# A change to a kernel

A Trainium2 kernel in raw Bass. Each change is traced through the code before it is run; then its result is given, and at the end why.

## The inputs

From the reference program:

~~~python
kernel_name = 'mk_decoder_postln_d1_seqx_r2_d645f7'
~~~

The reference program's inputs, by name, type and shape:

~~~text
x: float32 [32, 100, 512]
ctx_1024: float32 [32, 722, 512]
L0_attn_Wq: float32 [512, 512]
L0_attn_Wk: float32 [512, 512]
L0_attn_Wv: float32 [512, 512]
L0_attn_Wo: float32 [512, 512]
L0_attn_bo: float32 [512]
L0_attn_w: float32 [16]
L0_attn_v: float32 [16]
L0_xattn_Wq: float32 [512, 512]
L0_xattn_bq: float32 [512]
L0_xattn_Wk: float32 [512, 512]
L0_xattn_bk: float32 [512]
L0_xattn_Wv: float32 [512, 512]
L0_xattn_bv: float32 [512]
L0_xattn_Wo: float32 [512, 512]
L0_xattn_bo: float32 [512]
L0_ffn_w_gate: int32 [1536, 512]
L0_ffn_w_up: int32 [1536, 512]
L0_ffn_w_down: int32 [512, 1536]
~~~

## The kernel

This version passes the check below. Parts that the changes do not touch are left out, as marked.

~~~python
from contextlib import ExitStack
import math
import concourse.bass as bass
from concourse import mybir
B, T, S, D, H = 32, 100, 722, 512, 16
HD = D // H
F = 1536
P = 128
KD = D // P
KF = F // P
N = B * T
GT = 640
NG = N // GT
TT = GT // P
HALF = GT // 2
HALF_P = P // 2
QUADS = H // 4
# ... lines 18 to 20 left out
ISQ = float(HD) ** -0.5
EXACT = 4096.0
MASK = 2.0 ** 100
# ... lines 24 to 27 left out
I32 = mybir.dt.int32
# ... lines 29 to 35 left out
def wait_apart(eng, sem, value, passed):
    wait(eng, sem, value)
    eng.sem_inc(passed, 1)
def later(g):
    return not isinstance(g, int) or g > 0
def col(base, width):
    return slice(base, base + width) if isinstance(base, int) else bass.ds(base, width)
def products(pe, out, terms, chunks, lhs, rhs):
    last = None
    for k in range(chunks):
        for n, (a, b) in enumerate(terms):
            last = pe.matmul(out, lhs(a, k), rhs(b, k),
                             start=(k == 0 and n == 0), stop=(k == chunks - 1 and n == len(terms) - 1))
    return last
SPLIT = ((0, 0), (0, 1), (1, 0))
class Split:
    def __init__(self, sb, name, shape):
        self.parts = [sb(name + "_high", shape, F32R), sb(name + "_low", shape, F32R)]
    def __getitem__(self, part):
        return self.parts[part]
def split_weights(raws, targets, staging, sem_loaded, sem_high, sem_low, present=0):
    every = range(len(raws))
    def loaded(n):
        return 16 * ((n - present) // 2 + 1) if n >= present else 0
    def load(sp, which=every):
        for n in which:
            wait(sp, sem_high, KD * (n - 1))
            wait(sp, sem_low, KD * (n - 1))
            sp.dma_start(staging[n % 2], raws[n]).then_inc(sem_loaded[n % 2], 16)
    def high(act, which=every, chunks=range(KD)):
        for n in which:
            for k in chunks:
                wait(act, sem_loaded[n % 2], loaded(n))
                act.activation(targets[n][0][:, k, :], staging[n % 2][:, k, :], ACT.Copy).then_inc(sem_high, 1)
    def low(dve, which=every, chunks=range(KD)):
        for n in which:
            for k in chunks:
                wait(dve, sem_high, KD * n + k + 1)
                wait(dve, sem_loaded[n % 2], loaded(n))
# ... lines 75 to 81 stand in the diff
    UNITS = 2 * HALVES + TT
    TOTAL = NG * UNITS
    BEFORE = 11
    V_RING = 3
    V_UNIT = (8, 9, 18, 19, 20)
    RING = 3
    EXTRA = 80
    HH = H // 2
    BLOCKS = P // 32
    MOVES = BLOCKS * (BLOCKS - 1) // 2
    QU = KD * 2
    TURN_AFTER = {0: 0, 2: 1, 3: 2, 5: 3, 6: 4}
    LAST_UNITS = 28
    with ExitStack() as ctx, ExitStack() as of_attention, ExitStack() as of_units, ExitStack() as of_outputs:
        def sb(name, shape, dt=F32):
            return of_attention.enter_context(nc.sbuf_tensor("A_" + name, shape, dt))
        def right(held, name, shape, dt=F32):
            return held.enter_context(nc.sbuf_tensor(name, shape, dt, side="right"))
        def unit_sb(name, shape, dt=F32):
            return right(of_units, "A_" + name, shape, dt)
        def out_sb(name, shape, dt=F32):
            return right(of_outputs, "C_" + name, shape, dt)
        def psum(name):
            return ctx.enter_context(nc.psum_tensor("A_" + name, [P, 512], F32))
        staging = [right(ctx, f"wstage{i}", [P, KD, D]) for i in range(2)]
        ident = cross_w("ident", [P, P], F32)
        minus_half = cross_w("minus_half", [P, 1], F32)
        largest = cross_w("biggest1", [P, 1], F32), cross_w("biggest_all", [P, 1], F32), cross_w("inexact", [P, 1], I32)
        W = [Split(unit_sb, n, [P, KD, D]) for n in ("wq", "wk", "wv")]
        wv_raw = unit_sb("wv_raw", [P, KD, D])
        xraw = unit_sb("xraw", [P, KD, GT])
# ... lines 113 to 120 stand in the diff
        turned = sb("turned", [P, BLOCKS, H, 32])
        pT = [wv_raw[:, :, :].rearrange("p k n -> p (k n)").rearrange("p (a h r) -> p a h r", a=BLOCKS, r=32),
              sb("pT", [P, BLOCKS, H, 32])]
        neg_max = sb("neg_max", [T, 2, H])
        rowsum, inv = sb("rowsum", [T, 2, HH]), sb("inv", [T, 2, HH])
        oo = [sb(f"o{i}", [P, QUADS, T]) for i in range(2)]
        qk = [sb(n, [P, KD, RING * HALF + EXTRA]) for n in "qk"]
        ps_s = ctx.enter_context(nc.psum_tensor("A_ps_s", [P, 4, 512], F32))
        ps_t, ps_o = psum("ps_t"), psum("ps_o")
        ps_a = [psum(f"ps_a{i}") for i in range(2)]
        ps_u = [*ps_a, ps_t]
        first_loaded = [sem("A_first_loaded0"), sem("A_first_loaded1")]
        x_loaded, x_high, x_low = sem("A_x_loaded"), sem("A_x_high"), sem("A_x_low")
        first_high, first_low = sem("A_first_high"), sem("A_first_low")
        wq_loaded = [sem(f"A_wq_loaded{m}") for m in range(KD)]
# ... lines 136 to 142 stand in the diff
        s_done, rel_done, max_done = (sem("A_" + n) for n in ("s_done", "rel_done", "max_done"))
        exp_done, inv_done, norm_done = (sem("A_" + n) for n in ("exp_done", "inv_done", "norm_done"))
        turn_done, pv_done, o_done = (sem("A_" + n) for n in ("turn_done", "pv_done", "o_done"))
# ... lines 146 to 152 stand in the diff
            return r // KD, r % KD, h
        def units_before(s):
            return min(TOTAL, BEFORE + -(-TOTAL * s // B))
        def slot(s, i):
            first, last = units_before(s), units_before(s + 1)
            return range(min(first + i, last), min(first + i + 1, last) if i < 3 else last)
        def in_ring(t):
            return t // HALF % RING * HALF + t % HALF
        def scored_before(n):
            return -(-(n - RING + 1) * HALF // T)
        def beyond(n):
            first = n * HALF // T * T
# ... lines 165 to 188 left out
        ints = [out_sb(f"ints{j}", [P, F], I32) for j in range(3)]
        cross = [Split(cross_w, n, [P, KD, D]) for n in ("cross_wk", "cross_wv")]
        ctx_at = nc.sbuf_base
        ctx0 = Split(lambda n, shape, dt: nc.alloc_sbuf_tensor_at(n, shape, dt, offset=ctx_at + (n[-3:] == "low") * 4 * KD * S),
# ... lines 193 to 212 left out
        with nc.Block() as block:
            c_load, c_high, c_low = split_weights([r.rearrange("(k p) n -> p k n", p=P) for r in raws], norm_w + cross,
                                                  [t[:, :, :] for t in staging], w_loaded_c, w_high_c, w_low_c, present=2)
            @block.sync
            def _(sp):
                x_cols = xT.rearrange("(k p) t -> p k t", p=P)
                o_tiled = o_d.rearrange("(m p) t -> p m t", p=P)
# ... lines 220 to 224 left out
                def store_unit(u):
                    g, r = divmod(u, UNITS)
                    if r in V_UNIT:
                        n = TT * g + V_UNIT.index(r)
                        sp.wait_ge(unit_out, u + 1)
                        sp.dma_start(v_d[col(n * P, P), :], v_out[n % V_RING]).then_inc(v_stored[n % V_RING], 16)
                def load_v(b):
# ... lines 232 to 234 left out
                    sp.dma_start(vs[b % 3][:, :], v_d[col(b * T, T), :]).then_inc(v_loaded[b % 3], 16)
# ... lines 236 to 248 left out
                def load_o(g):
                    wait(sp, o_low, TT * g)
                    sp.dma_start(oraw[:, :, :], o_d.rearrange("(k p) t -> p k t", p=P)[:, :, col(g * GT, GT)])\
# ... lines 252 to 256 left out
                def store(g):
                    sp.wait_ge(x1_done, TT * (g + 1))
                    sp.dma_start(x1_d[col(g * GT, GT), :].rearrange("(i p) n -> p i n", p=P), x1[:, :, :])\
                      .then_inc(x1_stored, 16)
                def store_q(g):
                    for m in range(KD):
                        sp.wait_ge(qf_done, QU * g + 2 * (m + 1))
                        sp.dma_start(cq_d.rearrange("(m p) t -> p m t", p=P)[:, m, col(g * GT, GT)],
                                     qo[:, m, :]).then_inc(q_stored, 16)
                def load_ints(g):
                    for j, w in enumerate((w_gate, w_up, w_down)):
                        wait(sp, biggest_done, 3 * (g - 1) + j + 1)
                        if j < 2:
                            src, dst = w[col(g * P, P), :], ints[j][:, :]
                        else:
                            src = w[col(g * (KF // KD * P), KF // KD * P), :].rearrange("(a p) n -> p a n", p=P)
# ... lines 273 to 278 stand in the diff
                        for m in range(KD):
                            sp.dma_start(staging[0][:, :, m * P:(m + 1) * P],
# ... lines 281 to 290 stand in the diff
                                 next_w[0][col(m * P, P), :].rearrange("(j d) n -> d j n", j=4)).then_inc(next_loaded, 16)
                def first_outputs(i):
                    sp.dma_start(oraw[:, :, i * P:(i + 1) * P],
                                 o_d.rearrange("(k p) t -> p k t", p=P)[:, :, i * P:(i + 1) * P]).then_inc(o_loaded, 16)
                def first_x(i):
                    sp.dma_start(xb[:, i, :], x[i * P:(i + 1) * P, :]).then_inc(xb_loaded, 16)
                stored = 0
                for s in range(B + 3):
                    while stored < units_before(s):
                        store_unit(stored)
                        stored += 1
                    if 1 <= s < B + 1:
# ... lines 303 to 321 left out
                    if s == LAST_UNITS + 3:
                        sp.dma_start(bo_b[:, :], bo.rearrange("(a n) -> a n", a=1).broadcast_to([P, D]))\
                          .then_inc(b_loaded, 16)
                        sp.dma_start(bq_c[:, :], bq).then_inc(b_loaded, 16)
# ... lines 326 to 343 left out
                    store(g + 1)
                    if g + 3 < NG:
                        load_o(g + 3)
                    store_q(g)
                    if g + 1 < KD:
                        load_ints(g + 1)
                    if g == 2:
                        sp.wait_ge(w_low_c, 4 * KD)
                        for k in range(KD):
                            sp.dma_start(ctx0_raw[k], ctxT.rearrange("b (k p) t -> b p k t", p=P)[0, :, k, :])\
                              .then_inc(ctx0_loaded, 16)
                sp.wait_ge(x1_stored, 16 * NG)
# ... lines 356 to 364 stand in the diff
                    if k == 0:
                        wait(pool, unit_done, UNITS * (g - 1))
                        pool.wait_ge(x_loaded, 16 * g)
                    pool.tensor_copy(xs[g % 2][0][:, k, :], xraw[:, k, :]).then_inc(x_high, 1)
                    pool.wait_ge(x_high, 2 + KD * (g - 1) + k)
                    pool.tensor_tensor(xs[g % 2][1][:, k, :], xraw[:, k, :], xs[g % 2][0][:, k, :].bitcast(F32),
                                       ALU.subtract).then_inc(x_low, 1)
                def normalise(b, half):
                    pool.wait_ge(inv_done, 2 * b + half + 1)
                    part = e[b % 2][0:T, HH * half:HH * (half + 1), 0:T]
                    pool.tensor_tensor(part, part, inv[:, half, :].unsqueeze(2).broadcast_to([T, HH, T]), ALU.mult)\
                        .then_inc(norm_done, 1)
# ... lines 377 to 385 left out
                def add_bias(g, i):
                    if i == 0:
                        pool.wait_ge(xb_loaded, 16 * (g + TT))
                    pool.tensor_tensor(xb[:, i, :], xb[:, i, :], bo_b[:, :], ALU.add).then_inc(xb_done, 1)
                pool.memset(minus_half[:, :], -0.5).then_inc(consts, 1)
                for tile in e:
                    pool.memset(tile[:, :, :], 0.0).then_inc(cleared, 1)
                pool.memset(pT[1][:, :, :, :], 0.0).then_inc(cleared, 1)
                second = slice(HALF, GT)
                pool.wait_ge(first_loaded[1], 16)
                pool.wait_ge(w_low, KD)
                pool.tensor_copy(xs[0][0][:, :, second], xraw[:, :, second]).then_inc(x_high, 1)
# ... lines 398 to 409 stand in the diff
                for s in range(1, B + 2):
                    if s >= 2:
                        copy_diagonal(s - 2, splits)
                    if s <= B:
                        normalise(s - 1, 0)
                        normalise(s - 1, 1)
                    for g in range(2, NG):
                        if 0 <= s - (6 * g - 8) < KD:
                            split_x(g, s - (6 * g - 8))
                            splits += 1
                pool.wait_ge(b_loaded, 32)
                for g in range(NG):
# ... lines 422 to 432 left out
                    pool.wait_ge(ctx0_high, k + 1)
                    pool.tensor_tensor(ctx0[1][:, k, :], ctx0_raw[k], ctx0[0][:, k, :].bitcast(F32), ALU.subtract)\
                        .then_inc(ctx0_low, 1)
                pool.wait_ge(ctx0_low, KD)
            @block.scalar
            def _(act):
                def high_w(n, k):
                    if n == 0:
                        act.wait_ge(wq_loaded[k], 16)
                        tile = slice(k * P, (k + 1) * P)
                        act.activation(W[0][0][:, :, tile], staging[0][:, :, tile], ACT.Copy).then_inc(w_high, 1)
                        return
# ... lines 445 to 457 stand in the diff
                    if r in V_UNIT:
                        n = TT * g + V_UNIT.index(r)
                        wait(act, v_stored[n % V_RING], 16 * (n // V_RING))
                        act.activation(v_out[n % V_RING], ps_u[u % 3][:, 0:D], ACT.Copy).then_inc(unit_out, 1)
                        return
                    which, m, h = block_of(r)
                    half = 2 * g + h
                    wait(act, s_done, scored_before(half))
                    first = half % RING * HALF
                    if beyond(half):
                        act.activation(qk[which][:, m, RING * HALF:RING * HALF + beyond(half)],
                                       ps_u[u % 3][:, 0:beyond(half)], ACT.Copy)
                    act.activation(qk[which][:, m, first:first + HALF], ps_u[u % 3][:, 0:HALF], ACT.Copy).then_inc(unit_out, 1)
                def exps(b, half):
                    act.wait_ge(max_done, 2 * b + half + 1)
                    wait(act, inv_done, 2 * (b - 1) + half + 1)
                    for i in range(HH):
                        h = HH * half + i
                        head = e[b % 2][0:T, h, 0:T]
                        act.activation(head, head, ACT.Exp, bias=neg_max[:, b % 2, h:h + 1],
                                       accum_out=rowsum[:, half, i:i + 1]).then_inc(exp_done, 1)
                def take_result(b):
                    act.wait_ge(pv_done, b + 1)
                    wait(act, o_stored[b % 2], 16 * (b // 2))
                    act.activation(oo[b % 2][:, :, :], ps_o[:, :].rearrange("p (m t) -> p m t", m=QUADS)[:, :, 0:T],
# ... lines 483 to 485 left out
                    act.wait_ge(o_loaded, 16 * (g + TT))
                    wait(act, y_done, TT * (g - 1) + i + 1)
                    act.activation(os[0][:, :, cols], oraw[:, :, cols], ACT.Copy).then_inc(o_high, 1)
                def high_x1(g, i):
                    n = TT * g + i
                    act.wait_ge(tx_done, n + 1)
                    wait(act, q_done, QU * g)
                    act.activation(x1s[0][:, :, i * P:(i + 1) * P],
                                   ps_tx[n % 2].rearrange("p (k c) -> p k c", k=KD), ACT.Copy).then_inc(th_done, 1)
                act.wait_ge(first_loaded[0], 16)
                for k in range(KD):
# ... lines 497 to 510 stand in the diff
                        if 0 <= c < B and i < 2:
                            exps(c, i)
                        for u in slot(s, i):
                            take_unit(u)
                        if b >= 0 and i == 2:
                            take_result(b)
                    if s == B - 2:
                        act.wait_ge(a_freed, 1)
                        act.wait_ge(next_loaded, 80)
                        c_high(act, [0], range(2))
                    if s == B - 1:
# ... lines 522 to 543 left out
            @block.vector
            def _(dve):
                def low_w(n):
                    for k in range(KD):
                        dve.wait_ge(w_high, KD * n + k + 1)
                        if n == 0:
                            dve.wait_ge(wq_loaded[k], 16)
                            tile = slice(k * P, (k + 1) * P)
                            dve.tensor_tensor(W[0][1][:, :, tile], staging[0][:, :, tile],
                                              W[0][0][:, :, tile].bitcast(F32), ALU.subtract).then_inc(w_low, 1)
                            continue
                        raw = (staging[1], wv_raw)[n - 1]
# ... lines 556 to 585 stand in the diff
                    dve.scalar_tensor_tensor(
                        e[b % 2][0:T, :, 0:T].rearrange("p (a m) t -> p a m t", a=4),
                        ps_s[0:T, :, 0:QT].rearrange("p a (m t) -> p a m t", t=T), FLOOR,
                        rhat[:, :, :].rearrange("p (a m) t -> p a m t", a=4), ALU.max, ALU.mult).then_inc(rel_done, 1)
                def maximum(b, half):
                    heads = slice(HH * half, HH * (half + 1))
                    dve.wait_ge(rel_done, b + 1)
                    wait(dve, exp_done, H * (b - 2) + HH * (half + 1))
                    dve.tensor_reduce(neg_max[:, b % 2, heads], e[b % 2][0:T, heads, 0:T], AX.X, ALU.max, negate=True)\
                       .then_inc(max_done, 1)
                def invert_sums(b, half):
                    dve.wait_ge(exp_done, H * b + HH * (half + 1))
                    wait(dve, norm_done, 2 * (b - 1) + half + 1)
                    dve.reciprocal(inv[:, half, :], rowsum[:, half, :]).then_inc(inv_done, 1)
# ... lines 600 to 612 left out
                def normalise(n):
# ... lines 614 to 618 left out
                    dve.tensor_scalar(x1[:, n % TT, :], r[n % 2][:, :], mv[n % 2][:, 0:1], rstd[n % 2][:, 0:1],
                                      ALU.subtract, ALU.mult).then_inc(x1_done, 1)
                def norm_tile(g, i):
# ... lines 622 to 626 left out
                    dve.tensor_tensor(r[s][:, :], ps_y[s][:, :], xb[:, i, :], ALU.add).then_inc(r_done, 1)
                    dve.wait_ge(r_done, n + 1)
                    dve.bn_stats(stats[s][:, :], r[s][:, :]).then_inc(stat_done, 1)
                    wait_apart(dve, stat_done, n + 1, passed)
                    dve.bn_aggr(mv[s][:, :], stats[s][:, :]).then_inc(mv_done, 1)
                    dve.wait_ge(mv_done, n + 1)
                    dve.tensor_scalar(var_eps[s][:, :], mv[s][:, 1:2], EPS, None, ALU.add).then_inc(eps_done, 1)
# ... lines 634 to 656 left out
                def scale_q(g):
                    for u in range(QU):
                        n = QU * g + u
                        dve.wait_ge(q_done, n + 1)
                        if u == 0:
                            wait(dve, q_stored, 64 * g)
                        dve.tensor_scalar(qo[:, u // 2, u % 2 * HALF:(u % 2 + 1) * HALF], ps_q[u % 4][:, 0:HALF],
                                          bq_c[:, u // 2:u // 2 + 1], ISQ, ALU.add, ALU.mult).then_inc(qf_done, 1)
                        if u in TURN_AFTER and g + 2 < NG:
                            low_o(g + 2, TURN_AFTER[u])
                        if u in (1, 4, 7) and g < KD:
                            look_at_ints(g, u // 3)
                dve.wait_ge(first_loaded[0], 16)
                for k in range(KD):
# ... lines 671 to 684 stand in the diff
                    if c < B:
                        scale(c)
                    if s == B + 1:
                        dve.wait_ge(a_freed, 1)
                        dve.wait_ge(next_loaded, 80)
                        c_low(dve, [0], range(2))
                    if b >= 0:
                        invert_sums(b, 1)
                    if s == B + 1:
                        c_low(dve, [0], range(2, KD))
                    for half in range(2):
                        if c < B:
# ... lines 697 to 717 left out
            def _(pe):
                def unit(u):
# ... lines 720 to 728 left out
                    if r in V_UNIT:
                        i = V_UNIT.index(r)
                        pe.wait_ge(w_low, 3 * KD)
# ... lines 732 to 736 left out
                    pe.wait_ge(w_low, KD * which + m + 1 if which == 0 else 2 * KD)
# ... lines 738 to 740 left out
                def scores(b):
# ... lines 742 to 744 left out
                    for m in range(QUADS):
                        for j in range(4):
                            r = slice(HD * j, HD * (j + 1))
                            last = pe.matmul(ps_s[0:T, j, m * T:(m + 1) * T], qk[0][r, m, first:first + T], qk[1][r, m, first:first + T],
                                             start=True, stop=True, tile_position=(HD * j, 0))
                    last.then_inc(s_done, 1)
                def weighted_sum(b):
# ... lines 752 to 755 left out
                    for bank in range(QUADS):
                        for m in range(4):
                            c = (4 * m + bank) * HD
                            last = pe.matmul(ps_o[HD * m:HD * (m + 1), bank * P:(bank + 1) * P], vs[b % 3][:, c:c + HD],
                                             pT[b % 2][0:T, :, 4 * bank + m, :], start=True, stop=True, tile_position=(0, HD * m))
                    last.then_inc(pv_done, 1)
# ... lines 762 to 768 left out
                def transpose_x1(g, i):
# ... lines 770 to 772 left out
                    for k in range(KD):
                        last = pe.transpose(ps_tx[n % 2][:, k * P:(k + 1) * P], x1[:, i, k * P:(k + 1) * P],
                                            ident[:, :])
                    last.then_inc(tx_done, 1)
# ... lines 777 to 780 left out
                        wait(pe, qf_done, n - 3)
                        products(pe, ps_q[u % 4][:, 0:HALF], SPLIT, KD,
                                 lambda a, k: norm_w[1][a][:, k, m * P:(m + 1) * P],
                                 lambda b, k: x1s[b][:, k, h * HALF:(h + 1) * HALF]).then_inc(q_done, 1)
                def between(s, i):
                    if s == B + 1 and i > 1:
                        if i == 2:
                            pe.wait_ge(w_low_c, KD)
                        project_o(0, i - 2)
                    elif i < 3:
                        wait(pe, unit_out, TOTAL)
                        pe.matmul(ps_a[i % 2][0:T, 0:QT], ident[0:T, 0:T], rhat[:, 0:4, :].rearrange("p m t -> p (m t)"),
# ... lines 793 to 799 stand in the diff
                            unit(u)
                        if i == (0 if s > LAST_UNITS else 2) and s < B:
                            scores(s)
                        if s > LAST_UNITS:
                            between(s, i)
                        if i == 1 and s >= 3:
                            weighted_sum(s - 3)
                project_o(0, 2)
                weighted_sum(B - 1)
                for i in range(3, TT):
                    project_o(0, i)
                pe.wait_ge(rel_done, B)
# ... lines 812 to 821 left out
def phase_cross_and_feed_forward(nc, sem, passed, ctxT, cq_d, held, bk, bv, o_d, x1_d, wo, bo, w_gate, w_up, w_down, biggest, out):
# ... lines 823 to 828 left out
    PAIRS = H // 2
    KU = 2 * QUADS
# ... lines 831 to 847 left out
    RESULT_AT = {1: QUADS * B - 2, 5: QUADS * B - 1}
    TURNED_FREE = {5: QUADS * B - 2, 16: QUADS * B - 1}
    FC = F // KD
    CONVERT_AT = {0: (2,), 1: (3,), 2: (4,), 9: (5,), 11: (6,), 13: (7,), 15: (8,), 17: (9,), 19: (10,), 21: (11,)}
    with ExitStack() as ctx:
        W, ident, minus_half, biggest1, biggest_all, inexact, ctx0, q_stored = held
# ... lines 854 to 856 left out
        class Region:
            def __init__(self, start, end):
                self.at, self.end = start, end
            def __call__(self, name, shape, dt=F32):
                held = nc.alloc_sbuf_tensor_at(name, shape, dt, offset=self.at)
                self.at += -(-4 * math.prod(shape[1:]) // 32) * 32
                assert self.at <= self.end
                return held
# ... lines 865 to 876 left out
        ks = rest("D_keys", [P, QUADS, S])
        qraw = rest("D_qraw", [P, QUADS, T])
        qs = rest("D_queries", [P, QUADS, BLOCKS, 32])
# ... lines 880 to 884 left out
        oo = [rest(f"D_o{i}", [P, QUADS, T]) for i in range(2)]
# ... lines 886 to 918 left out
        w_int, w_f32, w_f32r = weights("w_int", I32), weights("w_f32", F32), weights("w_f32r", F32R)
        with ExitStack() as of_attention:
            ps_s = of_attention.enter_context(nc.psum_tensor("D_ps_s", [P, 4 * PARTS * BANK_HALF], F32))
        of_head = ps_s[:, :].rearrange("p (h a c) -> p h a c", h=4, a=PARTS)
        def psum(name):
            return ctx.enter_context(nc.psum_tensor(name, [P, 512], F32))
# ... lines 925 to 929 left out
        b_loaded, consts = sem("D_b_loaded"), sem("D_consts")
# ... lines 931 to 940 left out
        moved = [sem(f"D_moved{m}") for m in range(QUADS)]
# ... lines 942 to 945 left out
        def moved_count(quad):
            return 16 * BLOCKS * BLOCKS * (quad // QUADS + 1)
        def moved_sem(quad):
            return moved[quad % QUADS]
# ... lines 950 to 962 left out
        for b in range(B):
# ... lines 964 to 968 left out
            for m in range(QUADS):
                sum_at[PAIRS * b + 2 * m + SUM_AFTER] = QUADS * b + m
# ... lines 971 to 977 left out
        turn, unit_count, before = {}, {}, []
# ... lines 979 to 1040 left out
        with nc.Block() as block:
            @block.sync
            def _(sp):
                c_rows = ctxT.rearrange("b (k p) t -> b p k t", p=P)
                o_rows = o_d.rearrange("(m p) t -> p m t", p=P)
                q_rows = cq_d.rearrange("(m p) t -> p m t", p=P)
# ... lines 1047 to 1058 left out
                def load_q(b):
                    wait(sp, q_done, QUADS * b)
                    sp.dma_start(qraw[:, :, :], q_rows[:, :, col(b * T, T)]).then_inc(q_loaded, 16)
                def store(b):
                    sp.wait_ge(o_done, QUADS * (b + 1))
# ... lines 1064 to 1072 left out
                eo_rows = o_d.rearrange("(k p) t -> p k t", p=P)
# ... lines 1074 to 1077 left out
                def load_x1(g, i):
                    if i % 2 == 0 or later(g) or i > 1:
                        wait(sp, sum_done["a"], TT * g + i - (0 if i == 0 else 1))
                    src = x1_d.rearrange("(t p) n -> t p n", p=P)
                    n = TT * g + i
                    sp.dma_start(x1b[i % 2][:, :], src[n] if isinstance(n, int) else
                                 src[bass.ds(n, 1)].rearrange("a p n -> (a p) n")).then_inc(x1_loaded[i % 2], 16)
                def store_out(g, i):
                    n = TT * g + i
                    sp.wait_ge(normed["b"], n + 1)
                    dst = out.rearrange("(t p) n -> t p n", p=P)
                    sp.dma_start(dst[n] if isinstance(n, int) else
                                 dst[bass.ds(n, 1)].rearrange("a p n -> (a p) n"), y[i % 2][:, :])\
# ... lines 1091 to 1111 left out
                for b in range(B - 1):
                    load_q(b + 1)
                    if b > 0:
                        move(QUADS * b - 1)
# ... lines 1116 to 1118 left out
                    move(QUADS * b)
# ... lines 1120 to 1125 left out
                    move(QUADS * b + 1)
# ... lines 1127 to 1129 left out
                    move(QUADS * b + 2)
                last = QUADS * B - 1
                move(last - 4)
                sp.dma_start(bo_b[:, :], bo.rearrange("(a n) -> a n", a=1).broadcast_to([P, D])).then_inc(bo_loaded, 16)
                for i in range(TT):
                    sp.dma_start(first_x1[i][:, :], x1_d[col(i * P, P), :]).then_inc(x1_loaded[i % 2], 16)
                move(last - 3)
                store(B - 2)
                move(last - 2)
# ... lines 1139 to 1141 left out
                move(last - 1)
# ... lines 1143 to 1145 left out
                move(last)
# ... lines 1147 to 1167 left out
            def _(pool):
                def normalise_first(s):
                    pool.wait_ge(inv_done, 2 * s + 1)
                    head = e[s % 2][:, 0, 0:S]
                    pool.tensor_scalar(head, head, inv[:, 2 * (s % 2):2 * (s % 2) + 1], None, ALU.mult)\
                        .then_inc(norm_done[0], 1)
                def block_queries(b, m):
                    pool.wait_ge(q_loaded, 16 * (b + 1))
                    wait(pool, s_done, QUADS * (b - 1) + m + 1)
                    pool.tensor_copy(qs[:, m, :, 0:QB], qraw[:, m, :].rearrange("p (a q) -> p a q", a=BLOCKS))\
                        .then_inc(q_done, 1)
                def split_piece(b, k):
                    if k == 0:
                        wait(pool, u_done, max((unit_count[i] for i in unit_count if i[1] == b - 2), default=0))
                    wait_apart(pool, c_loaded[k % 2], 32 * (b - 1) + 16 * (k // 2) + 16, passed)
# ... lines 1183 to 1196 left out
                last = QUADS * B - 1
                def add_bias(g, i):
# ... lines 1199 to 1203 left out
                    pool.tensor_tensor(rows, rows, bo_b[:, :], ALU.add).then_inc(x1b_done, 1)
# ... lines 1205 to 1233 left out
                for i in range(2):
                    pool.memset(fourth[i][:, :], 0.0).then_inc(consts, 1)
                    pool.memset(e[i][:, :, S:ST * P], 0.0).then_inc(consts, 1)
                    pool.memset(vs[i][:, ST - 1, :], 0.0).then_inc(consts, 1)
                pool.memset(qs[:, :, :, :], 0.0).then_inc(consts, 1)
                pool.wait_ge(consts, 8)
                pool.wait_ge(all_max, 1)
                pool.partition_all_reduce(biggest_all[:, :], biggest1[:, :], P, bass.bass_isa.ReduceOp.max)\
# ... lines 1242 to 1273 left out
            def _(act):
                def take_keys(b, u):
                    m, (first, end) = u // 2, HALVES[u % 2]
                    act.wait_ge(u_done, unit_count["k", b, u])
                    wait(act, s_done, QUADS * (b - 1) + m + 1)
                    act.activation(ks[:, m, first:end], bank("k", b, u)[:, 0:end - first], ACT.Identity,
                                   bias=bk_c[:, m:m + 1]).then_inc(k_done, 1)
                def take_values(b, i):
                    rows = P if i < ST - 1 else LAST
                    act.wait_ge(u_done, unit_count["v", b, i])
                    if i == 0:
                        wait(act, pv_done, QUADS * (b - 1))
# ... lines 1286 to 1292 left out
                def exps(n):
                    act.wait_ge(max_done, 2 * (n // 2) + 2)
                    wait(act, turn_done, 2 * (n // 2) - 2)
                    act.activation(e[n // 2 % 2][:, n % 2, 0:PARTS * PART].rearrange("p (a c) -> p a c", a=PARTS),
                                   parts_of(n), ACT.Exp, bias=neg_max[:, n % 4:n % 4 + 1],
# ... lines 1298 to 1313 left out
                act.wait_ge(consts, 8)
# ... lines 1315 to 1344 left out
                def silu_and_high(g, convert):
                    def high(u):
                        c, h = unit(u)
                        if not later(g) and u == 0:
                            act.wait_ge(s_done, QUADS * B)
                            act.wait_ge(pv_done, QUADS * (B - 1))
# ... lines 1351 to 1409 left out
            def _(dve):
# ... lines 1411 to 1415 left out
                def inverse(n):
                    dve.wait_ge(exp_done, n + 1)
                    wait(dve, norm_done[n % 2], n // 2 - 1)
                    dve.reciprocal(inv[:, n % 4:n % 4 + 1], rowsum[:, n % 4:n % 4 + 1]).then_inc(inv_done, 1)
# ... lines 1420 to 1427 left out
                def take_result(quad):
                    b, m = quad // QUADS, quad % QUADS
# ... lines 1430 to 1432 left out
                    dve.tensor_scalar(oo[b % 2][:, m, :], bank("o", quad, 0)[:, 0:T], bv_c[:, m:m + 1], None, ALU.add)\
# ... lines 1434 to 1436 left out
                dve.memset(of_head[:, :, PARTS - 1, PART - 1:PART], FAR).then_inc(consts, 1)
                dve.wait_ge(b_loaded, 32)
                dve.wait_ge(consts, 8)
# ... lines 1440 to 1456 left out
                def add_and_stats(name, n, add):
                    wait(dve, normed[name], n)
                    add(r[name][:, :]).then_inc(sum_done[name], 1)
                    dve.wait_ge(sum_done[name], n + 1)
                    dve.bn_stats(stats[name][:, :], r[name][:, :]).then_inc(stat_done[name], 1)
                    wait_apart(dve, stat_done[name], n + 1, passed)
                    dve.bn_aggr(mv[name][:, :], stats[name][:, :]).then_inc(mv_done[name], 1)
                    dve.wait_ge(mv_done[name], n + 1)
                    dve.tensor_scalar(var_eps[name][:, :], mv[name][:, 1:2], EPS, None, ALU.add)\
                       .then_inc(eps_done[name], 1)
                def normalise(name, n, dst):
                    dve.wait_ge(rstd_done[name], n + 1)
                    dve.tensor_scalar(dst, r[name][:, :], mv[name][:, 0:1], rstd[name][:, 0:1],
                                      ALU.subtract, ALU.mult).then_inc(normed[name], 1)
                def second_sum(g, i):
# ... lines 1472 to 1474 left out
                    add_and_stats("a", n, lambda dst: dve.tensor_tensor(dst, ps_y[:, :], x1_rows(g, i), ALU.add))
                def third_sum(g, i, down=ps_d):
                    n = TT * g + i
                    dve.wait_ge(d_done, n + 1)
                    add_and_stats("b", n, lambda dst: dve.scalar_tensor_tensor(
                        dst, down[:, :], FSCALE, x2[:, i, :], ALU.mult, ALU.add))
# ... lines 1481 to 1498 left out
                def gate(g):
                    for u in range(HU):
# ... lines 1501 to 1503 left out
                        dve.scalar_tensor_tensor(gated[u % 2][:, :], ps_u[u % 2][:, 0:HALF], FSCALE, gated[u % 2][:, :],
                                                 ALU.mult, ALU.mult).then_inc(h_done, 1)
# ... lines 1506 to 1553 left out
            def _(pe):
# ... lines 1555 to 1575 left out
                def scores(quad):
                    b, m = quad // QUADS, quad % QUADS
                    if quad == 0:
                        pe.wait_ge(consts, 8)
# ... lines 1580 to 1598 left out
                def weighted_sum(quad):
                    b, m = quad // QUADS, quad % QUADS
# ... lines 1601 to 1605 left out
                    for i in range(ST):
                        values = fourth[of_four(b)[0] % 2] if is_fourth(b) and i == ST - 1 else vs[b % 2][:, i, :]
                        for j in range(4):
                            c = m * P + j * HD
                            last = pe.matmul(out[HD * j:HD * (j + 1), 0:T], values[:, c:c + HD],
                                             pT[quad % 2][:, :, j, 32 * i:32 * i + QB],
                                             start=(i == 0), stop=(i == ST - 1), tile_position=(0, HD * j))
                    last.then_inc(pv_done, 1)
                last = QUADS * B - 1
# ... lines 1615 to 1627 left out
                def transpose_x2(g, i):
# ... lines 1629 to 1631 left out
                    for k in range(KD):
                        last = pe.transpose(ps_t[i % 2][:, k * P:(k + 1) * P], x2[:, i, k * P:(k + 1) * P],
                                            ident[:, :])
                    last.then_inc(t_done, 1)
                def feed_forward(w, view):
                    both = ((0, 0), (0, 1))
                    def gate_and_up(g):
                        for u in range(HU):
# ... lines 1640 to 1648 left out
                            for ps, which in ((ps_g, 0), (ps_u, 1)):
                                last = products(pe, ps[u % 2][:, 0:HALF], both, KD,
                                                lambda a, k: place(w, 2 * (c // 3) + which)[:, k, c % 3 * P:(c % 3 + 1) * P],
                                                lambda a, k: view(acts[a][:, k, h * HALF:(h + 1) * HALF]))
                            last.then_inc(gu_done, 1)
# ... lines 1654 to 1657 left out
                    def down(g, i, out=ps_d):
                        n = TT * g + i
                        if not later(g) and i == 0:
                            pe.wait_ge(int_done, PIECES)
                            pe.wait_ge(o_done, QUADS * B)
# ... lines 1663 to 1681 left out
                    weighted_sum(last - 2)
# ... lines 1683 to 1703 left out
                scores(last)
                weighted_sum(last - 3)
                project_o(0, 2)
                pe.wait_ge(flagged, 1)
                with pe.If(pe.value_load(inexact[0:1, 0:1], min_val=0, max_val=1) == 0):
                    feed_forward(w_f32r, lambda x: x)
                with pe.Else():
                    feed_forward(w_f32, lambda x: x.bitcast(F32))
def build_decoder(nc, x, xT, ctxT, a_wq, a_wk, a_wv, a_wo, a_bo, a_w, a_v,
                  x_wq, x_bq, x_wk, x_bk, x_wv, x_bv, x_wo, x_bo, w_gate, w_up, w_down, out):
    with ExitStack() as ctx:
        def sem(name):
            return ctx.enter_context(nc.semaphore(name))
# ... lines 1717 to 1730 stand in the diff
def kernel(x, ctx_1024, L0_attn_Wq, L0_attn_Wk, L0_attn_Wv, L0_attn_Wo, L0_attn_bo, L0_attn_w, L0_attn_v,
           L0_xattn_Wq, L0_xattn_bq, L0_xattn_Wk, L0_xattn_bk, L0_xattn_Wv, L0_xattn_bv, L0_xattn_Wo, L0_xattn_bo,
           L0_ffn_w_gate, L0_ffn_w_up, L0_ffn_w_down):
    import numpy as np
    import concourse.bacc as bacc
    from concourse.bass_utils import run_bass_kernel_spmd
    def columns(bias):
        return np.asarray(bias).reshape(KD, P).T
    tokens = np.asarray(x).reshape(N, D)
    given = {
        "x": tokens, "xT": tokens.T, "ctxT": np.asarray(ctx_1024).transpose(0, 2, 1),
        "a_wq": L0_attn_Wq, "a_wk": L0_attn_Wk, "a_wv": L0_attn_Wv, "a_wo": L0_attn_Wo, "a_bo": L0_attn_bo,
        "a_w": L0_attn_w, "a_v": L0_attn_v,
# ... lines 1744 to 1756 left out
    args["out"] = nc.dram_tensor("out_0", [N, D], F32, kind="ExternalOutput").ap()
# ... lines 1758 to 1760 left out
~~~

## The check

Each version is built for the chip and then run in the instruction-level simulator with its race detector on. The run must end, and the outputs must be finite and agree with the reference within bounds. A version can fail by a data race, a semaphore race, a deadlock, NaN or inf, wrong values, a read of memory that it has not written, or a refusal by the build. The simulator fills memory that was never written with NaN and refuses most reads of bytes that still belong to an earlier tile. The race detector takes semaphore waits and drains, with what follows from them, as order. Queue order serves between TensorE's matmuls and transposes, except in the row-tile case below; on another engine it does not order a compute instruction's write after an earlier compute instruction's read, whatever the distance. It also counts as data races, when nothing orders them, two engines on one PSUM bank and 32-partition quadrant, reads included; two matmuls from different row tiles of one tiling mode into one bank and quadrant; and two Pool instructions in which different Q7 cores both read or both write the same 16 partitions, the cores being counted from each operand's start partition. A wait on an engine's compute instruction covers its earlier compute instructions. Most reads of SBUF or PSUM bytes last written under another tensor's name are refused, padding included.

## Change 1, to the kernel above

~~~diff
--- before.py
+++ after.py
@@ -75,7 +75,7 @@
                 dve.tensor_tensor(targets[n][1][:, k, :], staging[n % 2][:, k, :],
                                   targets[n][0][:, k, :].bitcast(F32), ALU.subtract).then_inc(sem_low, 1)
     return load, high, low
-def phase_self_attention(nc, sem, passed, xT, wq, wk, wv, w, v, v_d, o_d, x, bo, bq, x1_d, cq_d, raws, cross_w,
+def phase_self_attention(nc, sem, passed, xT, wq, wk, wv, w, v, v_d, rows_d, o_d, x, bo, bq, x1_d, cq_d, raws, cross_w,
                          w_gate, w_up, w_down, biggest, ctxT):
     next_w = raws[0:2]
     HALVES = 2 * KD
@@ -113,8 +113,9 @@
         xs = [Split(unit_sb, f"x{i}", [P, KD, GT]) for i in range(2)]
         v_out = [staging[1][:, i, :] for i in range(V_RING)]
         of_units.close()
-        wb, vb, ev = (sb(n, [T, H]) for n in ("wb", "vb", "ev"))
-        dist_i, dist = sb("dist_i", [T, T], I32), sb("dist", [T, T])
+        wb, vb, ev = (sb(n, [H, 1]) for n in ("wb", "vb", "ev"))
+        dist_i, by_distance = sb("dist_i", [H, T], I32), sb("by_distance", [H, 2 * T])
+        falloff = by_distance[:, 0:T]
         rhat = sb("rhat", [T, H, T])
         vs = [sb(f"v{i}", [T, D]) for i in range(3)]
         e = [sb(f"e{i}", [P, H, P]) for i in range(2)]
@@ -136,7 +137,8 @@
         w_loaded = [None, *[sem(f"A_w_loaded{n}") for n in (1, 2)]]
         w_high, w_low, rows_loaded = sem("A_w_high"), sem("A_w_low"), sem("A_rows_loaded")
         next_loaded, consts = sem("A_next_loaded"), sem("A_consts")
-        arg_done, arg_exp, rhat_step, rhat_done = (sem("A_" + n) for n in ("arg_done", "arg_exp", "rhat_step", "rhat_done"))
+        arg_done, arg_exp, falloff_done = (sem("A_" + n) for n in ("arg_done", "arg_exp", "falloff_done"))
+        rows_stored, rhat_loaded = sem("A_rows_stored"), sem("A_rhat_loaded")
         unit_done, unit_out = sem("A_unit_done"), sem("A_unit_out")
         v_stored = [sem(f"A_v_stored{i}") for i in range(V_RING)]
         v_loaded = [sem(f"A_v_loaded{i}") for i in range(3)]
@@ -146,7 +148,6 @@
         moved, diag_done, cleared = sem("A_moved"), sem("A_diag_done"), sem("A_cleared")
         o_stored = [sem("A_o_stored0"), sem("A_o_stored1")]
         a_freed, b_freed = sem("A_freed"), sem("B_freed")
-        ARGS = 2 + H
         def block_of(r):
             h = 0 if r < HALVES else 1
             r -= 0 if h == 0 else HALVES + 2
@@ -273,6 +274,9 @@
                             dst = ints[j][:, :].rearrange("p (a n) -> p a n", n=D)
                         sp.dma_start(dst, src).then_inc(int_loaded[j], 16)
                 for h in range(2):
+                    if h == 1:
+                        for row, dst in ((w, wb), (v, vb)):
+                            sp.dma_start(dst[:, :], row.rearrange("(h a) -> h a", a=1)).then_inc(rows_loaded, 16)
                     sp.dma_start(xraw[:, :, h * HALF:(h + 1) * HALF], x_cols[:, :, col(h * HALF, HALF)])\
                       .then_inc(first_loaded[h], 16)
                     if h == 0:
@@ -281,10 +285,16 @@
                                          wq.rearrange("(k p) n -> p k n", p=P)[:, :, m * P:(m + 1) * P])\
                               .then_inc(wq_loaded[m], 16)
                 sp.dma_start(staging[1][:, :, :], wk.rearrange("(k p) n -> p k n", p=P)).then_inc(w_loaded[1], 16)
-                for row, dst in ((w, wb), (v, vb)):
-                    sp.dma_start(dst[:, :], row.rearrange("(a h) -> a h", a=1).broadcast_to([T, H])).then_inc(rows_loaded, 16)
                 sp.dma_start(wv_raw[:, :, :], wv.rearrange("(k p) n -> p k n", p=P)).then_inc(w_loaded[2], 16)
+                sp.wait_ge(falloff_done, 3)
+                sp.wait_ge(consts, 2)
+                sp.dma_start(rows_d, by_distance[:, :].unsqueeze(1).broadcast_to([H, T, 2 * T])).then_inc(rows_stored, 16)
                 load_x(1)
+                sp.wait_ge(rows_stored, 16)
+                for a in range(4):
+                    sheared = bass.AP(tensor=rows_d.tensor, offset=a * T * 2 * T + T - 1,
+                                      ap=[[2 * T - 1, T], [4 * T * 2 * T, QUADS], [1, T]])
+                    sp.dma_start(rhat[:, 4 * a:4 * a + 4, :], sheared).then_inc(rhat_loaded, 16)
                 sp.wait_ge(w_low, KD)
                 for m in range(4):
                     sp.dma_start(staging[0][HD * m:HD * (m + 1), :, :],
@@ -356,9 +366,10 @@
                 store_q(NG - 1)
             @block.gpsimd
             def _(pool):
-                pool.iota(dist_i[:, :], [[-1, T]], base=0, channel_multiplier=1).then_inc(consts, 1)
+                pool.iota(dist_i[:, :], [[-1, T]], base=T - 1, channel_multiplier=0).then_inc(consts, 1)
+                pool.memset(by_distance[:, T:2 * T], -MASK).then_inc(consts, 1)
                 pool.memset(ident[:, :], 0.0).then_inc(consts, 1)
-                pool.wait_ge(consts, 2)
+                pool.wait_ge(consts, 3)
                 pool.affine_select(out=ident[:, :], in_=ident[:, :], compare_op=ALU.not_equal, fill=1.0,
                                    base=0, pattern=[[-1, P]], channel_multiplier=1).then_inc(consts, 1)
                 def split_x(g, k):
@@ -398,12 +409,8 @@
                 pool.wait_ge(x_high, 1)
                 pool.tensor_tensor(xs[0][1][:, :, second], xraw[:, :, second], xs[0][0][:, :, second].bitcast(F32),
                                    ALU.subtract).then_inc(x_low, 1)
-                for k in range(KD - 1):
+                for k in range(KD):
                     split_x(1, k)
-                pool.wait_ge(rhat_step, 2 * QUADS + 1)
-                pool.affine_select(out=rhat[:, :, :], in_=rhat[:, :, :], compare_op=ALU.is_ge, fill=-MASK,
-                                   base=0, pattern=[[0, H], [-1, T]], channel_multiplier=1).then_inc(rhat_done, 1)
-                split_x(1, KD - 1)
                 pool.memset(pT[0], 0.0).then_inc(cleared, 1)
                 pool.wait_ge(cleared, 4)
                 splits = 1 + KD
@@ -445,13 +452,11 @@
                     raw = (staging[1], wv_raw)[n - 1]
                     act.wait_ge(w_loaded[n], 16)
                     act.activation(W[n][0][:, k, :], raw[:, k, :], ACT.Copy).then_inc(w_high, 1)
-                def table_exp(m):
-                    if m == 0:
-                        act.wait_ge(rows_loaded, 32)
-                        act.activation(ev[:, :], vb[:, :], ACT.Exp).then_inc(arg_exp, 1)
-                    act.wait_ge(arg_done, 2 + 4 * (m + 1))
-                    heads = rhat[:, 4 * m:4 * m + 4, :]
-                    act.activation(heads, heads, ACT.Exp).then_inc(arg_exp, 1)
+                def falloff_exps():
+                    act.wait_ge(rows_loaded, 32)
+                    act.activation(ev[:, :], vb[:, :], ACT.Exp).then_inc(arg_exp, 1)
+                    act.wait_ge(arg_done, 3)
+                    act.activation(falloff, falloff, ACT.Exp).then_inc(arg_exp, 1)
                 def take_unit(u):
                     g, r = divmod(u, UNITS)
                     act.wait_ge(unit_done, u + 1)
@@ -497,14 +502,13 @@
                     act.activation(xs[0][0][:, k, 0:HALF], xraw[:, k, 0:HALF], ACT.Copy).then_inc(first_high, 1)
                 for k in range(KD):
                     high_w(0, k)
+                falloff_exps()
                 for k in range(KD):
                     high_w(1, k)
                 for u in range(units_before(0)):
                     take_unit(u)
                     if u < KD:
                         high_w(2, u)
-                    if 1 <= u <= QUADS:
-                        table_exp(u - 1)
                 for s in range(B + 3):
                     b, c = s - 3, s - 1
                     for i in range(4):
@@ -556,30 +560,22 @@
                         dve.wait_ge(w_loaded[n], 16)
                         dve.tensor_tensor(W[n][1][:, k, :], raw[:, k, :], W[n][0][:, k, :].bitcast(F32),
                                           ALU.subtract).then_inc(w_low, 1)
-                def table_arguments(m):
-                    if m == 0:
-                        dve.wait_ge(rows_loaded, 32)
-                        dve.wait_ge(consts, 1)
-                        dve.tensor_scalar(wb[:, :], wb[:, :], -1.0, None, ALU.mult).then_inc(arg_done, 1)
-                        dve.tensor_scalar(dist[:, :], dist_i[:, :], 0.0, None, ALU.max).then_inc(arg_done, 1)
-                        dve.wait_ge(arg_done, 2)
-                    for i in range(4):
-                        h = 4 * i + m
-                        dve.tensor_scalar(rhat[:, 4 * m + i, :], dist[:, :], wb[:, h:h + 1], vb[:, h:h + 1],
-                                          ALU.mult, ALU.add).then_inc(arg_done, 1)
-                def table_rest(m):
-                    heads, done = rhat[:, 4 * m:4 * m + 4, :], 2 * m
-                    dve.wait_ge(arg_exp, m + 2)
-                    if m == 0:
-                        dve.tensor_scalar(ev[:, :], ev[:, :], 1.0, ISQ, ALU.add, ALU.mult).then_inc(rhat_step, 1)
-                    dve.tensor_scalar(heads, heads, 1.0, None, ALU.add).then_inc(arg_done, 1)
-                    dve.wait_ge(arg_done, ARGS + m + 1)
-                    dve.reciprocal(heads, heads).then_inc(rhat_step, 1)
-                    dve.wait_ge(rhat_step, done + 2)
-                    for i in range(4):
-                        h = 4 * i + m
-                        last = dve.tensor_scalar(rhat[:, 4 * m + i, :], rhat[:, 4 * m + i, :], ev[:, h:h + 1], None, ALU.mult)
-                    last.then_inc(rhat_step, 1)
+                def falloff_arguments():
+                    dve.wait_ge(rows_loaded, 32)
+                    dve.wait_ge(consts, 1)
+                    dve.tensor_scalar(wb[:, :], wb[:, :], -1.0, None, ALU.mult).then_inc(arg_done, 1)
+                    dve.tensor_scalar(falloff, dist_i[:, :], 0.0, None, ALU.max).then_inc(arg_done, 1)
+                    dve.wait_ge(arg_done, 2)
+                    dve.tensor_scalar(falloff, falloff, wb[:, 0:1], vb[:, 0:1], ALU.mult, ALU.add).then_inc(arg_done, 1)
+                def falloff_rest():
+                    dve.wait_ge(arg_exp, 2)
+                    dve.tensor_scalar(ev[:, :], ev[:, :], 1.0, ISQ, ALU.add, ALU.mult).then_inc(arg_done, 1)
+                    dve.tensor_scalar(falloff, falloff, 1.0, None, ALU.add).then_inc(falloff_done, 1)
+                    dve.wait_ge(falloff_done, 1)
+                    dve.reciprocal(falloff, falloff).then_inc(falloff_done, 1)
+                    dve.wait_ge(falloff_done, 2)
+                    dve.wait_ge(arg_done, 4)
+                    dve.tensor_scalar(falloff, falloff, ev[:, 0:1], None, ALU.mult).then_inc(falloff_done, 1)
                 def scale(b):
                     dve.wait_ge(s_done, b + 1)
                     wait(dve, turn_done, 2 * (b - 1))
@@ -671,14 +667,12 @@
                     dve.wait_ge(first_high, k + 1)
                     dve.tensor_tensor(xs[0][1][:, k, 0:HALF], xraw[:, k, 0:HALF], xs[0][0][:, k, 0:HALF].bitcast(F32),
                                       ALU.subtract).then_inc(first_low, 1)
+                falloff_arguments()
                 low_w(0)
+                falloff_rest()
                 low_w(1)
-                for m in range(QUADS):
-                    table_arguments(m)
                 low_w(2)
-                for m in range(QUADS):
-                    table_rest(m)
-                dve.wait_ge(rhat_done, 1)
+                dve.wait_ge(rhat_loaded, 64)
                 dve.wait_ge(cleared, 3)
                 for s in range(1, B + 2):
                     b, c = s - 2, s - 1
@@ -793,7 +787,7 @@
                                   start=True, stop=True)
                 for u in range(units_before(0)):
                     unit(u)
-                pe.wait_ge(consts, 3)
+                pe.wait_ge(consts, 4)
                 for s in range(B + 2):
                     for i in range(4):
                         for u in slot(s, i):
@@ -1717,14 +1711,14 @@
         def dram(name, shape):
             return nc.dram_tensor(name, shape, F32, kind="Internal").ap()
         passed = sem("passed")
-        v_d = dram("self_v", [N, D])
+        v_d, rows_d = dram("self_v", [N, D]), dram("self_rows", [H, T, 2 * T])
         o_d, x1_d = dram("self_o", [D, N]), dram("x1", [N, D])
         cq_d, co_d = dram("cross_q", [D, N]), dram("cross_o", [D, N])
         biggest = ctx.enter_context(nc.sbuf_tensor("biggest", [P, 3], F32))
         with ExitStack() as outer:
             def cross_w(name, shape, dt):
                 return outer.enter_context(nc.sbuf_tensor(name, shape, dt))
-            held = phase_self_attention(nc, sem, passed, xT, a_wq, a_wk, a_wv, a_w, a_v, v_d, o_d, x, a_bo,
+            held = phase_self_attention(nc, sem, passed, xT, a_wq, a_wk, a_wv, a_w, a_v, v_d, rows_d, o_d, x, a_bo,
                                         x_bq, x1_d, cq_d, (a_wo, x_wq, x_wk, x_wv), cross_w, w_gate, w_up, w_down, biggest, ctxT)
             phase_cross_and_feed_forward(nc, sem, passed, ctxT, cq_d, held, x_bk, x_bv, co_d, x1_d, x_wo, x_bo,
                                          w_gate, w_up, w_down, biggest, out)
~~~

### Trace

1. The diff, hunk by hunk.
- Signature: `rows_d` is added.
- Tiles: `wb, vb, ev` shrink to [16,1], `dist_i` becomes [16,100], and `dist` gives way to `by_distance` [16,200], with `falloff` its first 100 columns.
- Semaphores: `rhat_step` and `rhat_done` go; `falloff_done`, `rows_stored` and `rhat_loaded` come. `ARGS` goes.
- sync: the w and v loads move ahead of the second x half. Then come the waits `falloff_done` 3 and `consts` 2, one DMA into `rows_d`, `load_x(1)`, and four sheared DMAs into `rhat`.
- gpsimd: a new iota, an added memset of the mask half, and consts waits one higher. The block between `split_x(1, ..)` calls (wait on `rhat_step`, affine_select) is removed.
- scalar and vector: the table work becomes `falloff_exps`, `falloff_arguments` and `falloff_rest`. The vector engine waits `rhat_loaded` 64.
- tensor: `consts` 4. The builder adds the DRAM tensor [16,100,200].

2. Do the sheared indices give the old table? The source starts at `a*20000 + 99`, with steps 199 (query p), 80000 (i) and 1 (t). Element (p,i,t) is head a+4i, copy p, column 99-p+t. For p=0, t=0 the column is 99, where iota gives 99-99=0. For p=50, t=20 it is 69, distance 30 = p-t. For p=0, t=1 it is 100, the mask half. For p=99, t=99 it is 99, distance 0. The old code kept p-t>=0 and filled -MASK elsewhere, and slot 4m+i held head 4i+m. `rhat[:, 4*a:4*a+4]` holds heads a, a+4, a+8, a+12, which is the same. The largest offset is 60000+99+19701+240000+99 = 319899, below 320000. Indices and bounds hold.

3. Is the arithmetic the same? `falloff` = max(dist,0)·(-w)+v, then exp, +1, reciprocal, times (exp(v)+1)·ISQ. The scalars are [16,1] on the partitions of `falloff`, one head each. Columns 100 to 199 keep -MASK. Values hold.

4. Semaphores of that chain. `arg_done` reaches 1 (wb), 2 (max), 3 (argument); the scalar engine waits 3. `arg_exp` reaches 2, then the vector engine adds `arg_done` 4 and `falloff_done` 1, 2, 3, with waits 1, 2 and `arg_done` 4 before the final multiply. The DMA waits `falloff_done` 3, and `consts` 2 covers iota and the mask memset. `rows_stored` 16 is one whole DMA. `rhat_loaded` 64 is all four, so a partial count cannot pass. `rows_loaded` 32 is both loads in full. This closes.

5. Is there a cycle? The vector engine runs `falloff_arguments` before `low_w(0)`, needing only `rows_loaded` and `consts` 1. The scalar engine runs `high_w(0)`, then the exps, needing `arg_done` 3, which is already issued. `falloff_rest` then needs `arg_exp` 2. sync has issued wq, rows, x, wk and wv before its wait on `falloff_done`. Nothing printed waits backwards, so no deadlock shows.

6. Consts numbering. iota 1, mask 2, ident memset 3, affine_select 4, minus_half 5. The tensor engine's wait of 4 covers ident. The vector engine's `cleared` 3 covers minus_half, which precedes those memsets on the Pool queue. This holds for the printed users.

7. Space. Left growth: old 3·64 + 416 + 416 = 1024, new 3·32 + 416 + 800 = 1312 if padded to 32 B, so +288 B. The left attention stack is 1312 + rhat 6400 + vs 6144 + e 16384 + turned 8192 + pT 8192 + small 256 + oo 3200 + qk 33280 = 83360, plus about 672 held outside. Right: staging 16384 + W 49152 + wv_raw 8192 + xraw 10240 + xs 40960 = 124928. The sum is about 208960 against about 208 KiB (the Trainium skill, "SBUF — State Buffer": 224 KiB less 16 KiB of scratch). About 3900 B remain. The placement of output tiles is partly left out, so their overlap cannot be formed.

8. DMA operands. The SBUF source has partition as dim 0, a step-0 repeat and a contiguous 200-element run; a source may repeat. Each destination element is named once. The readback waits on the completion of the write, as the Trainium skill's "DMA: Bandwidth & Descriptors" asks.

9. The removed Pool block: which orders went with it? After `split_x` comes `pool.memset(pT[0], 0.0)`, and `pT[0]` is `wv_raw[:, :, :].rearrange(...)`, the raw wv buffer. Its users are the DMA `sp.dma_start(wv_raw...)` with `w_loaded[2]`, the scalar engine's `high_w(2, k)` reading `raw[:, k, :]`, and the vector engine's `low_w(2)`. Before, `pool.wait_ge(rhat_step, 2 * QUADS + 1)` stood ahead of the memset. rhat_step 9 came from `table_rest(3)`, issued on the vector engine after `low_w(2)`, whose wait on `w_high` 12 covered the scalar engine's reads as well. So that wait also guarded wv_raw.

10. What does Pool wait for now before that memset? `consts` 3, `first_loaded[1]`, `w_low` KD = 4, `x_high`, and for k=0 of g=1 `wait(pool, unit_done, UNITS * 0)` plus `x_loaded` 16. `w_low` 4 is `low_w(0)` only; `low_w(2)` ends at 12. `x_loaded` 16 comes from `load_x(1)`, issued after `falloff_done` 3. The vector engine raises that before `low_w(1)`, so it too says nothing of `low_w(2)`. The inner waits of `load_x` are left out, but it reuses xraw, whose readers (`first_high`, `first_low`, `x_high`, `x_low`) are not tied to wv_raw; sync's own printed `wait_ge(w_low, KD)` comes after it.

11. Could `x_high` waits help? `x_high` is raised by Pool itself. The scalar engine reaches `high_w(2, u)` only inside the unit loop, after `take_unit(u)` for u = 0..3. Nothing on that path reaches Pool before the memset. The 16-partition cores of Pool write all 128 partitions of wv_raw, the bytes both engines read. So the write after those reads is unordered.

12. The consequence. Program order across engines orders nothing, so this is a race even where Pool arrives late. If it arrives early, part of Wv becomes zero and v would be wrong, but the missing order exists on every schedule.

13. Weighing. The new table, the DRAM round trip and the counts close. The lost `rhat_step` wait leaves `memset(pT[0])` unordered with `high_w(2)` and `low_w(2)`; the race detector should meet it first, ahead of any wrong value at the end. The only doubt is the unprinted body of `load_x`.

Verdict before the run: it fails with a data race (chance of passing: 6 in 100).

### Result

The version failed with a data race.

~~~text
RaceCondition: Single-core race (core 0)
WRITE(A_wv_raw) without proper synchronization with prior op READ(A_wv_raw) which is DVE instruction #20, but this WRITE is only synchronized with DVE instructions through #15.
Prior Instruction I-2574 : DVE TensorTensor wait:S[A_w_loaded2]>=16 out=[dt.float32r@A_wv_low_set:[[2048, 128], [1, 512]]] in=[dt.float32@A_wv_raw_set:[[2048, 128], [1, 512]], dt.float32@A_wv_high_set:[[2048, 128], [1, 512]]] op=AluOpType.subtract  update:S[A_w_low]++1
Current Instruction I-699 :  PL Memset out=[dt.float32@A_wv_raw_set:[[2048, 128], [1, 2048]]] mode=Const constant=0  update:S[A_cleared]++1
~~~

## Trying a fix

Steps 9 to 11 found this. DVE #20 is the first subtract of `low_w(2)`; #15 ends `falloff_rest`, reached through `x_loaded`. PL I-699 is `memset(pT[0])`. The removed `rhat_step` wait ordered them. `w_low` 12 must replace it: `low_w(2)` finished, itself after `w_high` 12 and `w_loaded[2]`.

~~~diff
--- before.py
+++ after.py
@@ -412,4 +412,5 @@
                 for k in range(KD):
                     split_x(1, k)
+                pool.wait_ge(w_low, 3 * KD)
                 pool.memset(pT[0], 0.0).then_inc(cleared, 1)
                 pool.wait_ge(cleared, 4)
~~~

`w_low` ends at exactly 12, so the wait covers every reader of `wv_raw` and its load. No cycle shows: `low_w(2)` needs `high_w(2)`, which needs `w_loaded[2]` and, of the units, only the first four, and all of `split_x(1, k)` now precedes the wait. `normalise(0)` still follows `cleared` 4, so the first moves into `pT[0]` stay behind the memset. No space is added. The remaining risk is a second fault in the sheared reads or the left-out tile placement, which the early stop may have hidden. Chance of passing: 86 in 100.

The patched version passed the check.

The run confirms that one wait closes the race and that no second fault or cycle shows in the check; the patched version was not run on a chip. That the first moves into `pT[0]` follow `normalise(0)` rests on left-out lines; the check found no race there. The patch cures the fault and keeps the whole change. It gives up only a memset ahead of `low_w(2)`, which the old code did not allow either. "`w_low` 12 must replace it" is too strong: any wait covering all readers would serve.

## Why change 1 failed

The check takes waits and drains, with what follows from them, as order, so a write has to wait for another engine's earlier reads, also under an alias such as `pT[0]`. Before the change `rhat_step` 9 gave that order: its last increment came from `table_rest(3)`, issued after `low_w(2)`. A chip is exposed too: the Trainium skill's architecture page calls unsynced concurrent access a real hazard, and a memset that lands between the load of `wv_raw` and its last reads would zero data that those reads still need.

The trace in hindsight. Steps 9 to 11 decided it and hold: the removed wait had also guarded `wv_raw`, and no remaining wait reached `low_w(2)`.

Step 10 rested partly on the left-out waits of `load_x`; the message's "through #15" shows that they added no later vector order. Steps 5 and 7 left doubts about a cycle and the space; the patched version, with only the wait added, settles both for the check.

To carry over. When a change removes a block together with its semaphore wait, list every later read and write that the wait also ordered, including those through an alias such as `pT[0]` over `wv_raw`, and find what still orders each one after the earlier accesses that it conflicts with.
